# Windowed cross-attention followed by a top-two mixture of low-rank experts

A Trainium2 kernel in raw Bass, and a series of changes to it. Each change is traced through the code, then its result is given.

The kernel runs 32 batches through a software pipeline whose step handles five batches at once, named `later`, `ahead`, `cur`, `prev` and `old`; the first and last steps are peeled and a loop of two steps per trip covers the rest. The sync queue loads inputs and scatters queries and values into the block-diagonal buffers `q_diag` and `v_diag`, and the tensor engine does the projections, scores, weighted sums, transposes and expert products in PSUM. The scalar engine evacuates PSUM and takes exponentials, the vector engine does maxima, sums, transposes and gating, and the GpSimd engine forms low halves and normalises weights. Large float32 operands are split into a high and a low part and multiplied in three passes. Beyond the order of issue in each queue, ordering between instructions comes from counting semaphores; `Batch.count` derives most of their targets from the batch number and the increments per batch.

## The inputs

The reference program's inputs, by name, type and shape:

~~~text
x: float32 [32, 128, 1024]
ctx_4096: float32 [32, 128, 1024]
L0_xattn_Wq: float32 [128, 128]
L0_xattn_bq: float32 [128]
L0_xattn_Wk: float32 [128, 128]
L0_xattn_bk: float32 [128]
L0_xattn_Wv: float32 [128, 128]
L0_xattn_bv: float32 [128]
L0_xattn_Wo: float32 [128, 128]
L0_xattn_bo: float32 [128]
L0_ffn_gate_w: float32 [8, 1024]
L0_ffn_lora_A: float32 [8, 64, 1024]
L0_ffn_lora_B: float32 [8, 1024, 64]
~~~

## The kernel

This version passes the check below.

~~~python
from contextlib import ExitStack
import numpy as np
import concourse.bass as bass
from concourse import mybir
F32 = mybir.dt.float32
F32R = mybir.dt.float32r
BF16 = mybir.dt.bfloat16
U32 = mybir.dt.uint32
ALU = mybir.AluOpType
ACT = mybir.ActivationFunctionType
AX_X = mybir.AxisListType.X
P = 128
T = 1024
BATCHES = 32
HEADS = 8
HD = P // HEADS
WINDOW = 16
PAD_LEFT = WINDOW // 2
QT = 16
KT = 32
TILES = T // QT
CHUNKS = 4
CT = TILES // CHUNKS
CW = CT * KT
HT = TILES // 2
GROUPS = 4
KPAD = T + 2 * PAD_LEFT
BLOCKS = T // KT + 1
VPAD = BLOCKS * KT
STRIDE = KT + QT
PC = CT * STRIDE
PAIRS = 4
HALVES = 2
HALF_P = P // HALVES
PW = P // PAIRS
EXPERTS = 8
RANK = 64
ER = EXPERTS * RANK
FK = T // P
EK = ER // P
HALF = T // 2
ER2 = ER // 2
DW = ER + EXPERTS
D1 = ER2 + EXPERTS
EPS = 1e-5
SCALE = HD ** -0.5
MASKED = -1e30
class Batch:
    def __init__(self, j, c):
        self.j, self.c = j, c
    def count(self, per, k):
        fixed = per * self.c + k
        return fixed if isinstance(self.j, int) and self.j == 0 else self.j * (2 * per) + fixed
    def turn(self, k):
        fixed = 16 * (self.c // 2 + k)
        return fixed if isinstance(self.j, int) and self.j == 0 else self.j * 16 + fixed
    @property
    def parity(self):
        return self.c % 2
    def row(self, eng):
        return self.c if isinstance(self.j, int) and self.j == 0 else eng.snap(self.j * 2 + self.c)
def build(nc, x, ctx, wqkvo, biases, down_w, up_w, ident_in, masks_in, consts_in, out):
    with ExitStack() as stack:
        def sb(name, shape, dt=F32):
            return stack.enter_context(nc.sbuf_tensor(name, shape, dt))
        def psum(name, cols):
            return stack.enter_context(nc.psum_tensor(name, [P, cols], F32))
        def sem(name):
            return stack.enter_context(nc.semaphore(name))
        w_split = sb("w_split", [P, 2, 4 * P], F32R)
        down_split = sb("down_split", [P, 2, FK * DW], F32R)
        up_split = sb("up_split", [P, 2, EK * T], F32R)
        ident = sb("ident", [P, P])
        mask_rows = sb("mask_rows", [P, P], BF16)
        mask_cols = sb("mask_cols", [P, CW], BF16)
        bias = sb("bias", [P, 4])
        bq_scaled = sb("bq_scaled", [P, 1])
        consts = sb("consts", [P, 4 + EXPERTS])
        q_diag = sb("q_diag", [P, 2, HT, HALF_P])
        v_diag = sb("v_diag", [P, EK * T])
        raw = sb("raw", [P, T])
        src_split = sb("src_split", [P, 2, T], F32R)
        resid_pair = sb("resid_pair", [P, 2 * T])
        resid = [resid_pair[:, n * T:(n + 1) * T] for n in range(2)]
        q_xn2 = sb("q_xn2", [P, T])
        k_sb = sb("k_sb", [P, KPAD])
        v_sb = sb("v_sb", [P, VPAD])
        v_t = sb("v_t", [P, PW * BLOCKS])
        prob = sb("prob", [P, 2 * PC])
        prob_t = sb("prob_t", [P, CHUNKS * PC])
        attn = sb("attn", [P, T])
        mid_split = sb("mid_split", [P, 2, T], F32R)
        h_sb = sb("h_sb", [P, ER])
        ht_split = sb("ht_split", [P, 2, ER], F32R)
        row_max = sb("row_max", [P, TILES])
        row_sum = sb("row_sum", [P, TILES])
        row_inv = sb("row_inv", [P, TILES])
        stats = sb("stats", [P, 2, 2, 6])
        moments = sb("moments", [P, 2, 2])
        var_eps = sb("var_eps", [P, 2])
        rstd = sb("rstd", [P, 2])
        shift = sb("shift", [P, 2])
        logits = sb("logits", [P, EXPERTS])
        top = sb("top", [P, 8])
        top_at = sb("top_at", [P, 8], U32)
        top_atf = sb("top_atf", [P, 2])
        gate = sb("gate", [P, 5])
        fences = sb("fences", [P, 3])
        pick = sb("pick", [P, 3, EXPERTS])
        bank_a = psum("bank_a", T)
        bank_b = [psum(f"bank_b{m}", CW) for m in range(CHUNKS)]
        bank_c = psum("bank_c", T)
        small_in = sem("small_in")
        weights_in = [sem(f"weights_in{n}") for n in range(5)]
        weights_hi, weights_lo = sem("weights_hi"), sem("weights_lo")
        masks_ready, bq_ready = sem("masks_ready"), sem("bq_ready")
        pads_zero = sem("pads_zero")
        q_diag_zero, v_diag_zero = sem("q_diag_zero"), sem("v_diag_zero")
        raw_in = sem("raw_in")
        resid_in = [sem("resid_in0"), sem("resid_in1")]
        stored = [sem("stored0"), sem("stored1")]
        q_placed = [sem("q_placed0"), sem("q_placed1")]
        v_placed = sem("v_placed")
        q_done, k_done, v_done = sem("q_done"), sem("k_done"), sem("v_done")
        down_done, pv_done, ht_done = sem("down_done"), sem("pv_done"), sem("ht_done")
        scores_done, o_done = sem("scores_done"), sem("o_done")
        up_done, xt_done = sem("up_done"), sem("xt_done")
        q_out, k_out, v_out = sem("q_out"), sem("k_out"), sem("v_out")
        prob_zero = sem("prob_zero")
        gap_exp, even_out, ht_hi = sem("gap_exp"), sem("even_out"), sem("ht_hi")
        exp_done, xt_hi = sem("exp_done"), sem("xt_hi")
        v_t_done, gate_step, h_done = sem("v_t_done"), sem("gate_step"), sem("h_done")
        attn_done, attn_hi = sem("attn_done"), sem("attn_hi")
        ln1_step, xn_done, xn_hi = sem("ln1_step"), sem("xn_done"), sem("xn_hi")
        ht_lo, max_done, shifted = sem("ht_lo"), sem("max_done"), sem("shifted")
        sum_done, inv_done, prob_t_done = sem("sum_done"), sem("inv_done"), sem("prob_t_done")
        x1_done, ln2_step, xn2_done = sem("x1_done"), sem("ln2_step"), sem("xn2_done")
        ctx_hi, result_done, xt_lo = sem("ctx_hi"), sem("result_done"), sem("xt_lo")
        attn_lo, rstd1, xn_lo = sem("attn_lo"), sem("rstd1"), sem("xn_lo")
        prob_done, rstd2, ctx_lo = sem("prob_done"), sem("rstd2"), sem("ctx_lo")
        def piece(source, buffer, at, parts, lo, hi):
            return source[:, lo:hi], buffer[:, at:at + hi - lo], parts[:, :, lo:hi]
        pieces = (piece(wqkvo, attn, 0, w_split, 0, 4 * P),
                  piece(down_w, prob_t, 2 * DW, down_split, 0, 3 * DW),
                  piece(up_w, v_diag, 0, up_split, 0, EK * T),
                  piece(down_w, prob_t, 0, down_split, 3 * DW, 5 * DW),
                  piece(down_w, resid_pair, 0, down_split, 5 * DW, FK * DW))
        def weights_of(m):
            return prob[:, m % 2 * PC:(m % 2 + 1) * PC].rearrange("p (n j) -> p n j", j=STRIDE)[:, :, 0:KT]
        block = stack.enter_context(nc.Block())
        def steps(eng, step):
            first, tail = 3, 5
            loops = (BATCHES + 2 - first - tail) // 2
            def peeled(i):
                step(*(Batch(0, i + d) if 0 <= i + d < BATCHES else None for d in (2, 1, 0, -1, -2)))
            for i in range(-2, first):
                peeled(i)
            with eng.Fori(0, loops) as j:
                for u in range(2):
                    step(*(Batch(j, first + u + d) for d in (2, 1, 0, -1, -2)))
            for i in range(first + 2 * loops, BATCHES + 2):
                peeled(i)
        @block.sync
        def _(sp):
            def load_piece(n):
                source, buffer, _ = pieces[n]
                sp.dma_start(buffer, source).then_inc(weights_in[n], 16)
            def place_q(half):
                w = QT * HT
                for h in range(HEADS):
                    rows = slice(HD * h, HD * (h + 1))
                    at = HD * h % HALF_P
                    sp.dma_start(q_diag[rows, half, :, at:at + QT],
                                 q_xn2[rows, half * w:(half + 1) * w].rearrange(
                                     "p (n i) -> p n i", i=QT)).then_inc(q_placed[half], 16)
            def place_v():
                blocks = v_diag[:, 0:BLOCKS * HALF_P].rearrange("p (n c) -> p n c", c=HALF_P)
                for g in range(PAIRS):
                    rows = slice(PW * g, PW * (g + 1))
                    at = PW * g % HALF_P
                    sp.dma_start(blocks[rows, :, at:at + PW],
                                 v_t[rows, :].rearrange("p (n c) -> p n c", c=PW)).then_inc(v_placed, 16)
            def constants():
                load_piece(0)
                sp.dma_start(consts[:], consts_in).then_inc(small_in, 16)
                sp.dma_start(bias[:], biases).then_inc(small_in, 16)
                sp.dma_start(prob[:, 0:P + CW], masks_in).then_inc(small_in, 16)
                sp.dma_start(ident[:], ident_in).then_inc(small_in, 16)
            def step(later, ahead, cur, prev, old):
                later_row, ahead_row, prev_row, old_row = (b and b.row(sp) for b in (later, ahead, prev, old))
                if prev:
                    if prev.c >= 2:
                        sp.wait_ge(stored[prev.parity], prev.turn(0))
                    if prev.c <= 1:
                        sp.wait_ge(weights_lo, 5)
                    sp.dma_start(resid[prev.parity], x[prev_row]).then_inc(resid_in[prev.parity], 16)
                if ahead:
                    sp.wait_ge(xn_lo, ahead.count(1, 1))
                    sp.dma_start(raw[:], ctx[ahead_row]).then_inc(raw_in, 16)
                    if ahead.c == 0:
                        load_piece(3)
                        load_piece(4)
                if cur:
                    if cur.c >= 1:
                        sp.wait_ge(pv_done, cur.count(CHUNKS, 0))
                    else:
                        sp.wait_ge(v_diag_zero, 1)
                    sp.wait_ge(v_t_done, cur.count(1, 1))
                    place_v()
                if later:
                    if later.c >= 1:
                        sp.wait_ge(ctx_lo, later.count(1, 0))
                    sp.dma_start(raw[:], x[later_row]).then_inc(raw_in, 16)
                    if later.c == 0:
                        constants()
                        load_piece(1)
                        load_piece(2)
                if ahead:
                    if ahead.c >= 1:
                        sp.wait_ge(scores_done, ahead.count(CHUNKS, -2))
                    else:
                        sp.wait_ge(q_diag_zero, 1)
                    sp.wait_ge(q_out, ahead.count(1, 1))
                    place_q(0)
                    if ahead.c >= 1:
                        sp.wait_ge(scores_done, ahead.count(CHUNKS, 0))
                    place_q(1)
                if old:
                    sp.wait_ge(result_done, old.count(2, 2))
                    sp.dma_start(out[old_row], resid[old.parity]).then_inc(stored[old.parity], 16)
            steps(sp, step)
            sp.wait_ge(stored[0], 16 * (BATCHES // 2))
            sp.wait_ge(stored[1], 16 * (BATCHES // 2))
        @block.tensor
        def _(pe):
            pe.wait_ge(weights_lo, 1)
            pe.wait_ge(masks_ready, 2)
            pe.wait_ge(pads_zero, 5)
            def one_pass(n, dst, st, st_cols, mv, mv_cols, start, stop):
                s, m = ((0, 0), (0, 1), (1, 0))[n]
                return nc.tensor.matmul(dst, st[:, s, st_cols], mv[:, m, mv_cols],
                                        start=start and n == 0, stop=stop and n == 2)
            def product(*operands):
                for n in range(3):
                    last = one_pass(n, *operands)
                return last
            def project_pass(n, bank, which, source):
                half = slice(n // 3 * HALF, (n // 3 + 1) * HALF)
                return one_pass(n % 3, bank[:, half], w_split, slice(which * P, (which + 1) * P),
                                source, half, True, True)
            def tiles(m, s):
                return [(t, m % 2 * CT + t) for t in range(s * CT // GROUPS, (s + 1) * CT // GROUPS)]
            def open_scores(cur, m):
                if m >= 2 or cur.c >= 1:
                    pe.wait_ge(shifted, cur.count(CHUNKS, m - 1))
                nc.tensor.matmul(bank_b[m % 2][:], mask_rows[:], mask_cols[:],
                                 start=True, stop=False, skip_group_check=True)
            def scores_group(m, s):
                for t, n in tiles(m, s):
                    at = (m * CT + t) * QT
                    for z in range(HALVES):
                        rows = slice(z * HALF_P, (z + 1) * HALF_P)
                        last = nc.tensor.matmul(bank_b[m % 2][rows, t * KT:(t + 1) * KT],
                                                q_diag[rows, m // 2, n, :],
                                                k_sb[rows, at:at + KT], start=False,
                                                stop=t == CT - 1, skip_group_check=True)
                if s == GROUPS - 1:
                    last.then_inc(scores_done, 1)
            def weighted_group(m, s):
                for i in ((0, 1, 2), (3, 4), (5, 6), (7, 8))[s]:
                    lo, hi = max(2 * i - 1, 0), min(2 * i + 2, CT)
                    at = m * PC + 2 * i * STRIDE - (2 * i - lo) * KT
                    n = m * CT // 2 + i
                    for z in range(HALVES):
                        rows = slice(z * HALF_P, (z + 1) * HALF_P)
                        last = nc.tensor.matmul(bank_b[2 + m % 2][rows, lo * PW:hi * PW],
                                                v_diag[rows, n * HALF_P:(n + 1) * HALF_P],
                                                prob_t[rows, at:at + (hi - lo) * KT],
                                                start=i == 0, stop=i == CT // 2, skip_group_check=True)
                if s == GROUPS - 1:
                    last.then_inc(pv_done, 1)
            def transposes(bank, source, blocks):
                for f in blocks:
                    last = nc.tensor.transpose(bank[:, f * P:(f + 1) * P],
                                               source[:, f * P:(f + 1) * P], ident[:])
                return last
            def down(n, f):
                lo, hi = ((0, D1), (D1, DW))[n]
                last = product(bank_a[:, n * HALF:n * HALF + hi - lo], mid_split,
                               slice(f * P, (f + 1) * P), down_split,
                               slice(f * DW + lo, f * DW + hi), f == 0, f == FK - 1)
                if f == FK - 1:
                    last.then_inc(down_done, 1)
            def up(n, e):
                last = product(bank_a[:, n * HALF:(n + 1) * HALF], ht_split,
                               slice(e * P, (e + 1) * P), up_split,
                               slice(e * T + n * HALF, e * T + (n + 1) * HALF),
                               e == 0, e == EK - 1)
                if e == EK - 1:
                    last.then_inc(up_done, 1)
            def step(later, ahead, cur, prev, old):
                if cur:
                    pe.wait_ge(k_out, cur.count(1, 1))
                    pe.wait_ge(q_placed[0], cur.count(16 * HEADS, 16 * HEADS))
                for m in range(2):
                    if cur:
                        open_scores(cur, m)
                    for s in range(GROUPS):
                        if cur:
                            scores_group(m, s)
                        if cur and m == 0:
                            if s == 0 and old:
                                pe.wait_ge(x1_done, old.count(2, 2))
                            for n in ((0, 1), (2, 3), (4,), (5,))[s]:
                                last = project_pass(n, bank_c, 2, src_split)
                            if s == GROUPS - 1:
                                last.then_inc(v_done, 1)
                        if m == 1 and s < 2 and old:
                            if s == 0:
                                pe.wait_ge(xn2_done, old.count(1, 1))
                                if old.c >= 1:
                                    pe.wait_ge(result_done, old.count(2, 0))
                            transposes(bank_a, q_xn2, range(4 * s, 4 * s + 4)).then_inc(xt_done, 1)
                if prev:
                    pe.wait_ge(v_placed, prev.count(16 * PAIRS, 16 * PAIRS))
                for m in range(2, CHUNKS):
                    if prev:
                        pe.wait_ge(prob_t_done, prev.count(CHUNKS, m + 1))
                        pe.wait_ge(attn_done, prev.count(CHUNKS, m - 1))
                    for s in range(GROUPS):
                        if m == 2 and ahead:
                            if s == 0:
                                pe.wait_ge(xn_hi, ahead.count(1, 1))
                                pe.wait_ge(xn_lo, ahead.count(1, 1))
                                if cur:
                                    pe.wait_ge(v_out, cur.count(1, 1))
                            for n in ((0, 1), (2,), (3, 4), (5,))[s]:
                                last = project_pass(n, bank_c, 0, src_split)
                            if s == GROUPS - 1:
                                last.then_inc(q_done, 1)
                        if old:
                            if m == 2 and s == 0:
                                pe.wait_ge(xt_hi, old.count(2, 2))
                                pe.wait_ge(xt_lo, old.count(2, 2))
                                if old.c == 0:
                                    pe.wait_ge(weights_lo, 5)
                            down(0, (m - 2) * GROUPS + s)
                        if prev:
                            weighted_group(m, s)
                if cur:
                    pe.wait_ge(q_placed[1], cur.count(16 * HEADS, 16 * HEADS))
                for m in range(2, CHUNKS):
                    if cur:
                        open_scores(cur, m)
                    for s in range(GROUPS):
                        if cur:
                            scores_group(m, s)
                        if m == 2 and old:
                            down(1, 2 * s)
                            down(1, 2 * s + 1)
                if cur:
                    pe.wait_ge(v_placed, cur.count(16 * PAIRS, 16 * PAIRS))
                for m in range(2):
                    if cur:
                        pe.wait_ge(prob_t_done, cur.count(CHUNKS, m + 1))
                        if cur.c >= 1:
                            pe.wait_ge(attn_done, cur.count(CHUNKS, m - 1))
                    for s in range(GROUPS):
                        g = m * GROUPS + s
                        if g < 2 and ahead:
                            if g == 0:
                                pe.wait_ge(ctx_hi, ahead.count(1, 1))
                                pe.wait_ge(ctx_lo, ahead.count(1, 1))
                                pe.wait_ge(q_out, ahead.count(1, 1))
                            for n in range(3 * g, 3 * g + 3):
                                last = project_pass(n, bank_c, 1, src_split)
                            if g == 1:
                                last.then_inc(k_done, 1)
                        if g == 0 and old:
                            pe.wait_ge(h_done, old.count(2, 2))
                            transposes(bank_a, h_sb, range(EK)).then_inc(ht_done, 1)
                        if 3 <= g <= 5 and prev:
                            if g == 3:
                                pe.wait_ge(attn_hi, prev.count(1, 1))
                                pe.wait_ge(attn_lo, prev.count(1, 1))
                                if ahead:
                                    pe.wait_ge(k_out, ahead.count(1, 1))
                                elif cur:
                                    pe.wait_ge(v_out, cur.count(1, 1))
                            for n in (2 * g - 6, 2 * g - 5):
                                last = project_pass(n, bank_c, 3, mid_split)
                                if n % 3 == 2:
                                    last.then_inc(o_done, 1)
                        if old:
                            if g == 2:
                                pe.wait_ge(ht_hi, old.count(1, 1))
                                pe.wait_ge(ht_lo, old.count(1, 1))
                            for n in ((), (), (0,), (1,), (2,), (3,), (4, 5), (6, 7))[g]:
                                up(*divmod(n, EK))
                        if cur:
                            weighted_group(m, s)
            steps(pe, step)
        @block.scalar
        def _(act):
            def split_hi(n):
                _, exact, parts = pieces[n]
                act.wait_ge(weights_in[n], 16)
                nc.scalar.activation(parts[:, 0, :], exact, ACT.Copy).then_inc(weights_hi, 1)
            split_hi(0)
            act.wait_ge(small_in, 16 * 4)
            nc.scalar.activation(mask_rows[:], prob[:, 0:P], ACT.Copy).then_inc(masks_ready, 1)
            nc.scalar.activation(mask_cols[:], prob[:, P:P + CW], ACT.Copy).then_inc(masks_ready, 1)
            nc.scalar.activation(bq_scaled[:], bias[:, 0:1], ACT.Copy, scale=SCALE).then_inc(bq_ready, 1)
            def even_heads(b, m):
                act.wait_ge(pv_done, b.count(CHUNKS, m + 1))
                if m == 0 and b.c >= 1:
                    act.wait_ge(attn_lo, b.count(1, 0))
                src = bank_b[2 + m % 2][:].rearrange("p (n h i) -> p n h i", h=2, i=QT)
                dst = attn[:, m * CT * QT:(m + 1) * CT * QT]
                nc.scalar.activation(dst.rearrange("p (n i) -> p n i", i=QT), src[:, :, 0, :],
                                     ACT.Copy, scale=consts[:, 0:1]).then_inc(even_out, 1)
            def exponentials(cur, m):
                act.wait_ge(shifted, cur.count(CHUNKS, m + 1))
                nc.scalar.activation(weights_of(m), weights_of(m), ACT.Exp).then_inc(exp_done, 1)
            def step(later, ahead, cur, prev, old):
                if cur:
                    act.wait_ge(v_done, cur.count(1, 1))
                    if cur.c >= 1:
                        act.wait_ge(v_t_done, cur.count(1, 0))
                    nc.scalar.activation(v_sb[:, PAD_LEFT:PAD_LEFT + T], bank_c[:], ACT.Identity,
                                         bias=bias[:, 2:3]).then_inc(v_out, 1)
                if old:
                    for n in range(2):
                        act.wait_ge(xt_done, old.count(2, n + 1))
                        if n == 0:
                            act.wait_ge(o_done, old.count(2, 2))
                        half = slice(n * HALF, (n + 1) * HALF)
                        nc.scalar.activation(mid_split[:, 0, half], bank_a[:, half],
                                             ACT.Copy).then_inc(xt_hi, 1)
                if cur:
                    if cur.c == 0:
                        split_hi(3)
                        split_hi(4)
                    exponentials(cur, 0)
                    exponentials(cur, 1)
                if ahead:
                    act.wait_ge(q_done, ahead.count(1, 1))
                    if old:
                        act.wait_ge(xt_done, old.count(2, 2))
                    elif ahead.c >= 1:
                        act.wait_ge(q_placed[0], ahead.count(16 * HEADS, 0))
                        act.wait_ge(q_placed[1], ahead.count(16 * HEADS, 0))
                    if ahead.c == 0:
                        act.wait_ge(bq_ready, 1)
                    nc.scalar.activation(q_xn2[:], bank_c[:], ACT.Identity, bias=bq_scaled[:], scale=SCALE).then_inc(q_out, 1)
                if prev:
                    even_heads(prev, 2)
                if ahead:
                    if ahead.c == 0:
                        split_hi(1)
                        split_hi(2)
                if prev:
                    even_heads(prev, 3)
                if old:
                    act.wait_ge(gate_step, old.count(13, 7))
                    nc.scalar.activation(gate[:, 1:2], gate[:, 0:1], ACT.Exp).then_inc(gap_exp, 1)
                if old:
                    act.wait_ge(ht_done, old.count(1, 1))
                    if old.c >= 1:
                        act.wait_ge(up_done, old.count(2, 0))
                    nc.scalar.activation(ht_split[:, 0, :], bank_a[:, 0:ER], ACT.Copy).then_inc(ht_hi, 1)
                if cur:
                    exponentials(cur, 2)
                if ahead:
                    act.wait_ge(k_done, ahead.count(1, 1))
                    if ahead.c >= 1:
                        act.wait_ge(scores_done, ahead.count(CHUNKS, 0))
                    nc.scalar.activation(k_sb[:, PAD_LEFT:PAD_LEFT + T], bank_c[:], ACT.Identity,
                                         bias=bias[:, 1:2]).then_inc(k_out, 1)
                if cur:
                    exponentials(cur, 3)
                if cur:
                    even_heads(cur, 0)
                if prev:
                    act.wait_ge(ln2_step, prev.count(6, 6))
                    if ahead:
                        act.wait_ge(q_placed[0], ahead.count(16 * HEADS, 16 * HEADS))
                        act.wait_ge(q_placed[1], ahead.count(16 * HEADS, 16 * HEADS))
                    elif old:
                        act.wait_ge(xt_done, old.count(2, 2))
                    nc.scalar.activation(q_xn2[:], resid[prev.parity], ACT.Identity, bias=shift[:, 1:2],
                                         scale=rstd[:, 1:2]).then_inc(xn2_done, 1)
                if later:
                    act.wait_ge(ln1_step, later.count(6, 6))
                    nc.scalar.activation(raw[:], raw[:], ACT.Identity, bias=shift[:, 0:1],
                                         scale=rstd[:, 0:1]).then_inc(xn_done, 1)
                if cur:
                    even_heads(cur, 1)
            steps(act, step)
        @block.vector
        def _(dve):
            def split_lo(n):
                _, exact, parts = pieces[n]
                dve.wait_ge(weights_hi, n + 1)
                nc.vector.tensor_tensor(parts[:, 1, :], exact, parts[:, 0, :].bitcast(F32),
                                        ALU.subtract).then_inc(weights_lo, 1)
            split_lo(0)
            dve.wait_ge(small_in, 16 * 4)
            def fence(semaphore, which):
                nc.vector.memset(fences[:, which:which + 1], 0.0).then_inc(semaphore, 1)
            def layernorm_stats(which, source, semaphore, batch):
                for n in range(2):
                    nc.vector.bn_stats(stats[:, which, n, :],
                                       source[:, n * HALF:(n + 1) * HALF]).then_inc(semaphore, 1)
                dve.wait_ge(semaphore, batch.count(6, 2))
                fence(semaphore, which)
                nc.vector.bn_aggr(moments[:, which, :],
                                  stats[:, which, :, :].rearrange("p a b -> p (a b)")).then_inc(semaphore, 1)
                dve.wait_ge(semaphore, batch.count(6, 4))
                nc.vector.tensor_scalar(var_eps[:, which:which + 1], moments[:, which, 1:2], EPS, None,
                                        ALU.add).then_inc(semaphore, 1)
            def layernorm_shift(which, semaphore, batch):
                nc.vector.scalar_tensor_tensor(shift[:, which:which + 1], moments[:, which, 0:1], -1.0,
                                               rstd[:, which:which + 1], ALU.mult,
                                               ALU.mult).then_inc(semaphore, 1)
            def join_heads(prev, m):
                dve.wait_ge(even_out, prev.count(CHUNKS, m + 1))
                src = bank_b[2 + m % 2][:].rearrange("p (n h i) -> p n h i", h=2, i=QT)
                dst = attn[:, m * CT * QT:(m + 1) * CT * QT].rearrange("p (n i) -> p n i", i=QT)
                nc.vector.scalar_tensor_tensor(dst, src[:, :, 1, :], consts[:, 1:2], dst,
                                               ALU.mult, ALU.add).then_inc(attn_done, 1)
            def choose_experts(old):
                dve.wait_ge(down_done, old.count(2, 1))
                nc.vector.tensor_copy(logits[:], bank_a[:, ER2:D1]).then_inc(gate_step, 1)
                dve.wait_ge(gate_step, old.count(13, 1))
                fence(gate_step, 2)
                nc.vector.max(top[:], logits[:]).then_inc(gate_step, 1)
                dve.wait_ge(gate_step, old.count(13, 3))
                fence(gate_step, 2)
                nc.vector.max_index(top_at[:], top[:], logits[:]).then_inc(gate_step, 1)
                dve.wait_ge(gate_step, old.count(13, 5))
                nc.vector.tensor_copy(top_atf[:], top_at[:, 0:2]).then_inc(gate_step, 1)
                nc.vector.tensor_tensor(gate[:, 0:1], top[:, 1:2], top[:, 0:1],
                                        ALU.subtract).then_inc(gate_step, 1)
                dve.wait_ge(gap_exp, old.count(1, 1))
                nc.vector.tensor_scalar(gate[:, 2:3], gate[:, 1:2], 1.0, None, ALU.add).then_inc(gate_step, 1)
                dve.wait_ge(gate_step, old.count(13, 8))
                nc.vector.reciprocal(gate[:, 3:4], gate[:, 2:3]).then_inc(gate_step, 1)
                dve.wait_ge(gate_step, old.count(13, 9))
                nc.vector.tensor_tensor(gate[:, 4:5], gate[:, 1:2], gate[:, 3:4], ALU.mult).then_inc(gate_step, 1)
                dve.wait_ge(gate_step, old.count(13, 10))
                for n in range(2):
                    nc.vector.tensor_scalar(pick[:, n, :], consts[:, 4:4 + EXPERTS],
                                            top_atf[:, n:n + 1], gate[:, 3 + n:4 + n],
                                            ALU.is_equal, ALU.mult).then_inc(gate_step, 1)
                dve.wait_ge(gate_step, old.count(13, 12))
                nc.vector.tensor_tensor(pick[:, 2, :], pick[:, 0, :], pick[:, 1, :],
                                        ALU.add).then_inc(gate_step, 1)
                dve.wait_ge(gate_step, old.count(13, 13))
            def weigh_experts(old, n):
                experts = slice(n * EXPERTS // 2, (n + 1) * EXPERTS // 2)
                dve.wait_ge(down_done, old.count(2, n + 1))
                if n == 0 and old.c >= 1:
                    dve.wait_ge(ht_done, old.count(1, 0))
                nc.vector.tensor_tensor(
                    h_sb[:, n * ER2:(n + 1) * ER2].rearrange("p (e r) -> p e r", r=RANK),
                    bank_a[:, n * HALF:n * HALF + ER2].rearrange("p (e r) -> p e r", r=RANK),
                    pick[:, 2, experts].unsqueeze(2).broadcast_to([P, EXPERTS // 2, RANK]),
                    ALU.mult).then_inc(h_done, 1)
            def scores_shift(cur, m):
                cols = slice(m * CT, (m + 1) * CT)
                scores = bank_b[m % 2][:].rearrange("p (n j) -> p n j", j=KT)
                dve.wait_ge(scores_done, cur.count(CHUNKS, m + 1))
                nc.vector.tensor_reduce(row_max[:, cols], scores, AX_X, ALU.max).then_inc(max_done, 1)
                dve.wait_ge(max_done, cur.count(CHUNKS, m + 1))
                if m >= 2 or cur.c >= 1:
                    dve.wait_ge(prob_t_done, cur.count(CHUNKS, m - 1))
                else:
                    dve.wait_ge(prob_zero, 1)
                nc.vector.tensor_tensor(weights_of(m), scores,
                                        row_max[:, cols].unsqueeze(2).broadcast_to([P, CT, KT]),
                                        ALU.subtract).then_inc(shifted, 1)
            def weights_sum(cur, m):
                cols = slice(m * CT, (m + 1) * CT)
                dve.wait_ge(exp_done, cur.count(CHUNKS, m + 1))
                nc.vector.tensor_reduce(row_sum[:, cols], weights_of(m), AX_X, ALU.add).then_inc(sum_done, 1)
                dve.wait_ge(sum_done, cur.count(CHUNKS, m + 1))
                if m == 0 and cur.c >= 1:
                    dve.wait_ge(prob_done, cur.count(CHUNKS, 0))
                nc.vector.reciprocal(row_inv[:, cols], row_sum[:, cols]).then_inc(inv_done, 1)
            def weights_transpose(cur, m):
                dve.wait_ge(prob_done, cur.count(CHUNKS, m + 1))
                if cur.c >= 1:
                    dve.wait_ge(pv_done, cur.count(CHUNKS, m - 3))
                nc.vector.transpose(prob_t[:, m * PC:(m + 1) * PC],
                                    prob[:, m % 2 * PC:(m % 2 + 1) * PC]).then_inc(prob_t_done, 1)
            def v_transpose(cur):
                dve.wait_ge(v_out, cur.count(1, 1))
                if cur.c >= 1:
                    dve.wait_ge(v_placed, cur.count(16 * PAIRS, 0))
                nc.vector.transpose(v_t[:].rearrange("p (n c) -> p n c", c=PW),
                                    v_sb[:].rearrange("p (n j) -> p n j", j=KT)).then_inc(v_t_done, 1)
            def add_mixture(old, n):
                y = resid[old.parity][:, n * HALF:(n + 1) * HALF]
                dve.wait_ge(up_done, old.count(2, n + 1))
                nc.vector.tensor_tensor(y, bank_a[:, n * HALF:(n + 1) * HALF], y,
                                        ALU.add).then_inc(result_done, 1)
            def step(later, ahead, cur, prev, old):
                if ahead:
                    dve.wait_ge(xn_done, ahead.count(1, 1))
                    if cur:
                        dve.wait_ge(v_done, cur.count(1, 1))
                    nc.vector.tensor_copy(src_split[:, 0, :], raw[:]).then_inc(xn_hi, 1)
                if prev:
                    join_heads(prev, 1)
                if cur:
                    scores_shift(cur, 0)
                if old:
                    for n in range(2):
                        half = slice(n * HALF, (n + 1) * HALF)
                        dve.wait_ge(xt_hi, old.count(2, n + 1))
                        nc.vector.tensor_tensor(mid_split[:, 1, half], bank_a[:, half],
                                                mid_split[:, 0, half].bitcast(F32),
                                                ALU.subtract).then_inc(xt_lo, 1)
                if cur:
                    if cur.c == 0:
                        split_lo(3)
                    weights_sum(cur, 0)
                    v_transpose(cur)
                    scores_shift(cur, 1)
                    weights_transpose(cur, 0)
                    weights_sum(cur, 1)
                if ahead:
                    dve.wait_ge(raw_in, ahead.count(32, 32))
                    dve.wait_ge(q_done, ahead.count(1, 1))
                    nc.vector.tensor_copy(src_split[:, 0, :], raw[:]).then_inc(ctx_hi, 1)
                    if ahead.c == 0:
                        split_lo(1)
                        split_lo(2)
                if cur:
                    weights_transpose(cur, 1)
                if prev:
                    join_heads(prev, 2)
                if old:
                    choose_experts(old)
                    weigh_experts(old, 0)
                if prev:
                    join_heads(prev, 3)
                if old:
                    weigh_experts(old, 1)
                if prev:
                    dve.wait_ge(attn_done, prev.count(CHUNKS, CHUNKS))
                    if old:
                        dve.wait_ge(down_done, old.count(2, 2))
                    nc.vector.tensor_copy(mid_split[:, 0, :], attn[:]).then_inc(attn_hi, 1)
                if cur:
                    scores_shift(cur, 2)
                if old:
                    dve.wait_ge(ht_hi, old.count(1, 1))
                    nc.vector.tensor_tensor(ht_split[:, 1, :], bank_a[:, 0:ER],
                                            ht_split[:, 0, :].bitcast(F32),
                                            ALU.subtract).then_inc(ht_lo, 1)
                if cur:
                    weights_sum(cur, 2)
                    scores_shift(cur, 3)
                    weights_transpose(cur, 2)
                    weights_sum(cur, 3)
                if prev:
                    x1 = resid[prev.parity]
                    dve.wait_ge(resid_in[prev.parity], prev.turn(1))
                    for n in range(2):
                        half = slice(n * HALF, (n + 1) * HALF)
                        dve.wait_ge(o_done, prev.count(2, n + 1))
                        nc.vector.scalar_tensor_tensor(x1[:, half], bank_c[:, half], bias[:, 3:4],
                                                       x1[:, half], ALU.add,
                                                       ALU.add).then_inc(x1_done, 1)
                    dve.wait_ge(x1_done, prev.count(2, 2))
                    layernorm_stats(1, x1, ln2_step, prev)
                if later:
                    dve.wait_ge(raw_in, later.count(32, 16))
                    layernorm_stats(0, raw, ln1_step, later)
                if prev:
                    dve.wait_ge(rstd2, prev.count(1, 1))
                    layernorm_shift(1, ln2_step, prev)
                if cur:
                    join_heads(cur, 0)
                if later:
                    dve.wait_ge(rstd1, later.count(1, 1))
                    layernorm_shift(0, ln1_step, later)
                if cur:
                    weights_transpose(cur, 3)
                if old:
                    add_mixture(old, 0)
                    add_mixture(old, 1)
                if cur and cur.c == 0:
                    split_lo(4)
            steps(dve, step)
        @block.gpsimd
        def _(pool):
            for padded in (k_sb, v_sb):
                nc.gpsimd.memset(padded[:, 0:PAD_LEFT], 0.0).then_inc(pads_zero, 1)
                nc.gpsimd.memset(padded[:, PAD_LEFT + T:KPAD], 0.0).then_inc(pads_zero, 1)
            nc.gpsimd.memset(v_sb[:, KPAD:VPAD], 0.0).then_inc(pads_zero, 1)
            nc.gpsimd.memset(q_diag[:].rearrange("p a n c -> p (a n c)"), 0.0).then_inc(q_diag_zero, 1)
            pool.wait_ge(small_in, 16 * 4)
            pool.wait_ge(masks_ready, 2)
            nc.gpsimd.memset(prob[:], 0.0).then_inc(prob_zero, 1)
            def weights_norm(cur, m):
                cols = slice(m * CT, (m + 1) * CT)
                pool.wait_ge(inv_done, cur.count(CHUNKS, m + 1))
                nc.gpsimd.tensor_tensor(weights_of(m), weights_of(m), row_inv[:, cols].unsqueeze(2).broadcast_to([P, CT, KT]),
                                        ALU.mult).then_inc(prob_done, 1)
            def step(later, ahead, cur, prev, old):
                if ahead:
                    pool.wait_ge(xn_hi, ahead.count(1, 1))
                    nc.gpsimd.tensor_tensor(src_split[:, 1, :], raw[:], src_split[:, 0, :].bitcast(F32),
                                            ALU.subtract).then_inc(xn_lo, 1)
                if cur:
                    if cur.c == 0:
                        pool.wait_ge(weights_lo, 3)
                        nc.gpsimd.memset(v_diag[:], 0.0).then_inc(v_diag_zero, 1)
                    weights_norm(cur, 0)
                    weights_norm(cur, 1)
                if ahead:
                    pool.wait_ge(ctx_hi, ahead.count(1, 1))
                    nc.gpsimd.tensor_tensor(src_split[:, 1, :], raw[:], src_split[:, 0, :].bitcast(F32),
                                            ALU.subtract).then_inc(ctx_lo, 1)
                if prev:
                    pool.wait_ge(attn_hi, prev.count(1, 1))
                    nc.gpsimd.tensor_tensor(mid_split[:, 1, :], attn[:], mid_split[:, 0, :].bitcast(F32),
                                            ALU.subtract).then_inc(attn_lo, 1)
                if cur:
                    weights_norm(cur, 2)
                if cur:
                    weights_norm(cur, 3)
                if prev:
                    pool.wait_ge(ln2_step, prev.count(6, 5))
                    nc.gpsimd.tensor_tensor(rstd[:, 1:2], var_eps[:, 1:2], consts[:, 2:3],
                                            ALU.pow).then_inc(rstd2, 1)
                if later:
                    pool.wait_ge(ln1_step, later.count(6, 5))
                    nc.gpsimd.tensor_tensor(rstd[:, 0:1], var_eps[:, 0:1], consts[:, 2:3],
                                            ALU.pow).then_inc(rstd1, 1)
            steps(pool, step)
def shape_constants():
    rows = np.arange(P)
    mask_rows = (rows[:, None] == rows[None, :] % QT).astype(np.float32)
    key = np.arange(CW) % KT
    inside = (key[None, :] >= rows[:, None]) & (key[None, :] < rows[:, None] + WINDOW)
    mask_cols = np.where(inside | (rows[:, None] >= QT), 0.0, MASKED).astype(np.float32)
    consts = np.zeros((P, 4 + EXPERTS), np.float32)
    consts[:, 0] = rows // HD % 2 == 0
    consts[:, 1] = rows // HD % 2 == 1
    consts[:, 2] = -0.5
    consts[:, 3] = EPS
    consts[:, 4:] = np.arange(EXPERTS)
    return np.eye(P, dtype=np.float32), np.concatenate([mask_rows, mask_cols], axis=1), consts
def kernel(**inputs):
    import numpy as np
    import concourse.bacc as bacc
    from concourse import mybir
    from concourse.bass_utils import run_bass_kernel_spmd
    a = {k: np.asarray(v) for k, v in inputs.items()}
    x, ctx = a["x"], a["ctx_4096"]
    wqkvo = np.concatenate([a[f"L0_xattn_W{n}"].T for n in "qkvo"], axis=1)
    biases = np.stack([a[f"L0_xattn_b{n}"] for n in "qkvo"], axis=1)
    down = a["L0_ffn_lora_A"].reshape(ER, T)
    down = np.concatenate([down[:ER2], a["L0_ffn_gate_w"], down[ER2:]], axis=0)
    down = down.T.reshape(FK, P, DW).transpose(1, 0, 2).reshape(P, FK * DW)
    up = a["L0_ffn_lora_B"].transpose(0, 2, 1).reshape(EK, P, T).transpose(1, 0, 2).reshape(P, EK * T)
    ident, masks, consts = shape_constants()
    arrays = {
        "x": x, "ctx": ctx, "wqkvo": wqkvo, "biases": biases, "down_w": down, "up_w": up,
        "ident_in": ident, "masks_in": masks, "consts_in": consts,
    }
    arrays = {k: np.ascontiguousarray(v) for k, v in arrays.items()}
    nc = bacc.Bacc("TRN2", target_bir_lowering=False, num_devices=1)
    args = [nc.dram_tensor(k, v.shape, mybir.dt.from_np(v.dtype), kind="ExternalInput").ap()
            for k, v in arrays.items()]
    out = nc.dram_tensor("out", x.shape, mybir.dt.float32, kind="ExternalOutput").ap()
    build(nc, *args, out)
    r = run_bass_kernel_spmd(nc, [arrays], core_ids=[0])
    return r.results[0]["out"]
~~~

## The check

Each version is built for the chip and then run in the instruction-level simulator with its race detector on. The run must end, and the outputs must be finite and agree with the reference within bounds. A version can fail by a data race (a PSUM bank conflict among them), a semaphore race, a deadlock, NaN or inf, wrong values, a read of memory that it has not written, or a refusal by the build. The simulator fills memory that was never written with NaN and refuses most reads of bytes that still belong to an earlier tile.

## Change 1, to the kernel above

~~~diff
--- before.py
+++ after.py
@@ -77,7 +77,7 @@
         bq_scaled = sb("bq_scaled", [P, 1])
         consts = sb("consts", [P, 4 + EXPERTS])
         q_diag = sb("q_diag", [P, 2, HT, HALF_P])
-        v_diag = sb("v_diag", [P, EK * T])
+        v_diag = sb("v_diag", [P, PAIRS * PW * BLOCKS])
         raw = sb("raw", [P, T])
         src_split = sb("src_split", [P, 2, T], F32R)
         resid_pair = sb("resid_pair", [P, 2 * T])
@@ -174,11 +174,10 @@
                                  q_xn2[rows, half * w:(half + 1) * w].rearrange(
                                      "p (n i) -> p n i", i=QT)).then_inc(q_placed[half], 16)
             def place_v():
-                blocks = v_diag[:, 0:BLOCKS * HALF_P].rearrange("p (n c) -> p n c", c=HALF_P)
+                blocks = v_diag[:].rearrange("p (n c) -> p n c", c=P)
                 for g in range(PAIRS):
                     rows = slice(PW * g, PW * (g + 1))
-                    at = PW * g % HALF_P
-                    sp.dma_start(blocks[rows, :, at:at + PW],
+                    sp.dma_start(blocks[rows, :, PW * g:PW * (g + 1)],
                                  v_t[rows, :].rearrange("p (n c) -> p n c", c=PW)).then_inc(v_placed, 16)
             def constants():
                 load_piece(0)
@@ -271,12 +270,10 @@
                     lo, hi = max(2 * i - 1, 0), min(2 * i + 2, CT)
                     at = m * PC + 2 * i * STRIDE - (2 * i - lo) * KT
                     n = m * CT // 2 + i
-                    for z in range(HALVES):
-                        rows = slice(z * HALF_P, (z + 1) * HALF_P)
-                        last = nc.tensor.matmul(bank_b[2 + m % 2][rows, lo * PW:hi * PW],
-                                                v_diag[rows, n * HALF_P:(n + 1) * HALF_P],
-                                                prob_t[rows, at:at + (hi - lo) * KT],
-                                                start=i == 0, stop=i == CT // 2, skip_group_check=True)
+                    last = nc.tensor.matmul(bank_b[2 + m % 2][:, lo * PW:hi * PW],
+                                            v_diag[:, n * P:(n + 1) * P],
+                                            prob_t[:, at:at + (hi - lo) * KT],
+                                            start=i == 0, stop=i == CT // 2, skip_group_check=True)
                 if s == GROUPS - 1:
                     last.then_inc(pv_done, 1)
             def transposes(bank, source, blocks):
@@ -328,6 +325,8 @@
                         pe.wait_ge(prob_t_done, prev.count(CHUNKS, m + 1))
                         pe.wait_ge(attn_done, prev.count(CHUNKS, m - 1))
                     for s in range(GROUPS):
+                        if prev:
+                            weighted_group(m, s)
                         if m == 2 and ahead:
                             if s == 0:
                                 pe.wait_ge(xn_hi, ahead.count(1, 1))
@@ -345,8 +344,6 @@
                                 if old.c == 0:
                                     pe.wait_ge(weights_lo, 5)
                             down(0, (m - 2) * GROUPS + s)
-                        if prev:
-                            weighted_group(m, s)
                 if cur:
                     pe.wait_ge(q_placed[1], cur.count(16 * HEADS, 16 * HEADS))
                 for m in range(2, CHUNKS):
@@ -366,6 +363,8 @@
                         if cur.c >= 1:
                             pe.wait_ge(attn_done, cur.count(CHUNKS, m - 1))
                     for s in range(GROUPS):
+                        if cur:
+                            weighted_group(m, s)
                         g = m * GROUPS + s
                         if g < 2 and ahead:
                             if g == 0:
@@ -397,8 +396,6 @@
                                 pe.wait_ge(ht_lo, old.count(1, 1))
                             for n in ((), (), (0,), (1,), (2,), (3,), (4, 5), (6, 7))[g]:
                                 up(*divmod(n, EK))
-                        if cur:
-                            weighted_group(m, s)
             steps(pe, step)
         @block.scalar
         def _(act):
~~~

The change widens `v_diag` to full 128-column blocks, replaces the two half-partition matmuls of `weighted_group` by one, and calls it earlier within each group. Two things are to be checked: whether every `v_diag` element outside the blocks that `place_v` writes is zero when read, and whether the waits ahead of the moved `weighted_group` calls still cover `prob_t`, `v_diag` and `bank_b`.

`v_diag` has 4 × 32 × 33 = 4224 columns, 33 blocks of 128. `nc.gpsimd.memset(v_diag[:], 0.0)` covers them all, behind `weights_lo` 3, when the staged `up_w` has been split. `place_v` waits for `v_diag_zero` in batch 0 and writes rows 32g to 32g + 31, columns 32g to 32g + 31 of each block, the same places in every batch. Nothing writes elsewhere afterwards, so the off-diagonal elements stay zero. The block index `n` is 8m + i, at most 32.

The waits for `v_placed` (4 transfers × 16 = 64 per batch), `prob_t_done` and `attn_done` all stand before `for s in range(GROUPS)`, in both loops. Each moved call is still behind them. For `prev` and `m` 2, `attn_done` 4c + 1 means chunk 0 has left `bank_b[2]`; for `cur` and `m` 0, 4c - 1 means chunk 2 of the batch before has. The matmuls now overtaken write only `bank_a` and `bank_c`. `start=i == 0` clears all four quadrants once per chunk, and `pv_done` still rises once per chunk.

Verdict: it passes the check.

Result: the version passed the check.

## Change 2, on top of change 1

~~~diff
--- before.py
+++ after.py
@@ -30,8 +30,6 @@
 STRIDE = KT + QT
 PC = CT * STRIDE
 PAIRS = 4
-HALVES = 2
-HALF_P = P // HALVES
 PW = P // PAIRS
 EXPERTS = 8
 RANK = 64
@@ -76,7 +74,7 @@
         bias = sb("bias", [P, 4])
         bq_scaled = sb("bq_scaled", [P, 1])
         consts = sb("consts", [P, 4 + EXPERTS])
-        q_diag = sb("q_diag", [P, 2, HT, HALF_P])
+        q_diag = sb("q_diag", [P, 2, HEADS * QT * HT])
         v_diag = sb("v_diag", [P, PAIRS * PW * BLOCKS])
         raw = sb("raw", [P, T])
         src_split = sb("src_split", [P, 2, T], F32R)
@@ -169,10 +167,8 @@
                 w = QT * HT
                 for h in range(HEADS):
                     rows = slice(HD * h, HD * (h + 1))
-                    at = HD * h % HALF_P
-                    sp.dma_start(q_diag[rows, half, :, at:at + QT],
-                                 q_xn2[rows, half * w:(half + 1) * w].rearrange(
-                                     "p (n i) -> p n i", i=QT)).then_inc(q_placed[half], 16)
+                    sp.dma_start(q_diag[rows, half, h * w:(h + 1) * w],
+                                 q_xn2[rows, half * w:(half + 1) * w]).then_inc(q_placed[half], 16)
             def place_v():
                 blocks = v_diag[:].rearrange("p (n c) -> p n c", c=P)
                 for g in range(PAIRS):
@@ -257,12 +253,10 @@
             def scores_group(m, s):
                 for t, n in tiles(m, s):
                     at = (m * CT + t) * QT
-                    for z in range(HALVES):
-                        rows = slice(z * HALF_P, (z + 1) * HALF_P)
-                        last = nc.tensor.matmul(bank_b[m % 2][rows, t * KT:(t + 1) * KT],
-                                                q_diag[rows, m // 2, n, :],
-                                                k_sb[rows, at:at + KT], start=False,
-                                                stop=t == CT - 1, skip_group_check=True)
+                    last = nc.tensor.matmul(bank_b[m % 2][:, t * KT:(t + 1) * KT],
+                                            q_diag[:, m // 2, n:n + (P - 1) * HT + 1:HT],
+                                            k_sb[:, at:at + KT], start=False,
+                                            stop=t == CT - 1, skip_group_check=True)
                 if s == GROUPS - 1:
                     last.then_inc(scores_done, 1)
             def weighted_group(m, s):
@@ -297,6 +291,13 @@
                     last.then_inc(up_done, 1)
             def step(later, ahead, cur, prev, old):
                 if cur:
+                    if old:
+                        pe.wait_ge(x1_done, old.count(2, 2))
+                    else:
+                        pe.wait_ge(k_out, cur.count(1, 1))
+                    for n in range(6):
+                        last = project_pass(n, bank_c, 2, src_split)
+                    last.then_inc(v_done, 1)
                     pe.wait_ge(k_out, cur.count(1, 1))
                     pe.wait_ge(q_placed[0], cur.count(16 * HEADS, 16 * HEADS))
                 for m in range(2):
@@ -305,19 +306,12 @@
                     for s in range(GROUPS):
                         if cur:
                             scores_group(m, s)
-                        if cur and m == 0:
-                            if s == 0 and old:
-                                pe.wait_ge(x1_done, old.count(2, 2))
-                            for n in ((0, 1), (2, 3), (4,), (5,))[s]:
-                                last = project_pass(n, bank_c, 2, src_split)
-                            if s == GROUPS - 1:
-                                last.then_inc(v_done, 1)
-                        if m == 1 and s < 2 and old:
-                            if s == 0:
-                                pe.wait_ge(xn2_done, old.count(1, 1))
-                                if old.c >= 1:
-                                    pe.wait_ge(result_done, old.count(2, 0))
-                            transposes(bank_a, q_xn2, range(4 * s, 4 * s + 4)).then_inc(xt_done, 1)
+                        if m == 1 and s == 1 and old:
+                            pe.wait_ge(xn2_done, old.count(1, 1))
+                            if old.c >= 1:
+                                pe.wait_ge(result_done, old.count(2, 0))
+                            transposes(bank_a, q_xn2, range(0, 4)).then_inc(xt_done, 1)
+                            transposes(bank_a, q_xn2, range(4, FK)).then_inc(xt_done, 1)
                 if prev:
                     pe.wait_ge(v_placed, prev.count(16 * PAIRS, 16 * PAIRS))
                 for m in range(2, CHUNKS):
@@ -620,6 +614,7 @@
                                                 mid_split[:, 0, half].bitcast(F32),
                                                 ALU.subtract).then_inc(xt_lo, 1)
                 if cur:
+                    scores_shift(cur, 0)
                     if cur.c == 0:
                         split_lo(3)
                     weights_sum(cur, 0)
@@ -698,7 +693,7 @@
                 nc.gpsimd.memset(padded[:, 0:PAD_LEFT], 0.0).then_inc(pads_zero, 1)
                 nc.gpsimd.memset(padded[:, PAD_LEFT + T:KPAD], 0.0).then_inc(pads_zero, 1)
             nc.gpsimd.memset(v_sb[:, KPAD:VPAD], 0.0).then_inc(pads_zero, 1)
-            nc.gpsimd.memset(q_diag[:].rearrange("p a n c -> p (a n c)"), 0.0).then_inc(q_diag_zero, 1)
+            nc.gpsimd.memset(q_diag[:].rearrange("p a n -> p (a n)"), 0.0).then_inc(q_diag_zero, 1)
             pool.wait_ge(small_in, 16 * 4)
             pool.wait_ge(masks_ready, 2)
             nc.gpsimd.memset(prob[:], 0.0).then_inc(prob_zero, 1)
~~~

The change stores `q_diag` head by head, reads it with stride `HT` in full-height score matmuls, moves the V projection and transposes, and adds a `scores_shift(cur, 0)` call. Two things are to be checked: whether the column order `place_q` copies from `q_xn2` matches the strided read in `scores_group`, and whether `max_done` and `shifted` advance per batch as their waiters count them.

`place_q` copies 512 columns of `q_xn2` per head in their own order, so query 16n + i of a half lands at offset 16n + i of the head's block. `scores_group` takes column 32k + n with k = 16h + i, which is offset 32i + n. For n = 0 and i = 1 it reads query 32 where query 1 belongs. The scores are wrong, which only the comparison of outputs can show.

`scores_shift(cur, 0)` is now called twice per step, since the call after `join_heads(prev, 1)` stays. `max_done` and `shifted` rise by 5 per batch, while the waiters count 4.

In batch 0 there is no `old`, so the second call follows the first directly. Its wait for `scores_done` 1 is already met, and its `tensor_reduce` writes `row_max[:, 0:16]`. The first call's subtraction reads those columns. The vector engine has waited for `max_done` 1, which covers the first reduce, but for no `shifted`, so nothing orders the write after that read. The second subtraction also rewrites `weights_of(0)` after `shifted` 1 has released `exponentials(cur, 0)`.

Verdict: it fails with a data race.

Result: the version failed with a data race.

~~~text
RaceCondition: Single-core race (core 0)
WRITE(row_max) without proper synchronization with prior op READ(row_max) which is DVE instruction #20, but this WRITE is only synchronized with DVE instructions through #19.
Prior Instruction I-2886 : DVE TensorTensor wait:S[prob_zero]>=1 out=[dt.float32@prob_set:[[1536, 128], [48, 16], [1, 32]]] in=[dt.float32@bank_b0_set:[[512, 128], [1, 512]], dt.float32@row_max_set:[[64, 128], [1, 16], [0, 32]]] op=AluOpType.subtract  update:S[shifted]++1
Current Instruction I-2888 : DVE TensorReduce wait:S[scores_done]>=1 out=[dt.float32@row_max_set:[[64, 128], [1, 16]]] in=[dt.float32@bank_b0_set:[[512, 128], [32, 16], [1, 32]]] op=AluOpType.max axis=AxisListType.X  update:S[max_done]++1
~~~

## Change 3, on top of change 1

~~~diff
--- before.py
+++ after.py
@@ -610,8 +610,6 @@
                     nc.vector.tensor_copy(src_split[:, 0, :], raw[:]).then_inc(xn_hi, 1)
                 if prev:
                     join_heads(prev, 1)
-                if cur:
-                    scores_shift(cur, 0)
                 if old:
                     for n in range(2):
                         half = slice(n * HALF, (n + 1) * HALF)
~~~

The change removes the vector engine's `scores_shift(cur, 0)` call, which stood between `join_heads(prev, 1)` and the subtraction that writes the low half of `mid_split`. Two things are to be checked: whether `shifted` and `max_done` still reach the counts that `exponentials`, `open_scores` and `scores_shift` wait for, and whether `weights_of(0)` holds the shifted scores of chunk 0 before `exponentials` reads it.

Only `scores_shift` increments `shifted` and `max_done`. The calls left are those for chunks 1, 2 and 3, so each semaphore rises by 3 per batch against waits that count 4. In batch 0, `exponentials(cur, 0)` waits for `shifted` 1 with the count at 0.

The vector engine passes `split_lo(3)`, because `split_hi(3)` stands ahead of the exponentials on the scalar engine. It then reaches `weights_sum(cur, 0)`, which waits for `exp_done` 1. `exp_done` comes from `exponentials(cur, 0)`, which needs `shifted` 1. The next source of `shifted` is `scores_shift(cur, 1)`, behind `weights_sum(cur, 0)` in the vector queue. The circle is closed. `open_scores(cur, 2)` waits for `shifted` 1 and `weights_norm(cur, 0)` for `inv_done` 1, so the tensor and GpSimd engines stop too. The shortfall of `max_done` inside `scores_shift(cur, 1)` is never reached.

`weights_of(0)` lies in `prob[:, 0:768]` and holds only the zeros of the `prob` memset. No shifted score of chunk 0 is ever put there, and the exponential that would read it never starts.

Verdict: it deadlocks.

Result: the version deadlocked.

~~~text
DeadlockException: Deadlock detected!
simulate(): machine quiescent with 60 timeline(s) still parked — deadlock:
  core 0 I-2960: parked on SemWait { wait: SyncWait { sync_type: semaphore, id: 150, ant_name: Some("shifted"), wait_mode: sem_ge_imm, wait_value: Some(1), wait_reg: None }, receive_overhead_ns: 8 }
  core 0 I-2962: parked on DeviceAcquire { device: Engine { engine: Activation, component: WAIT_STAGE }, role: OTHER, parts: DeviceParts { mask: 65535, mode: 0 } }
  core 0 I-2965: parked on DeviceAcquire { device: Engine { engine: Activation, component: WAIT_STAGE }, role: OTHER, parts: DeviceParts { mask: 65535, mode: 0 } }
  core 0 I-3395: parked on SemWait { wait: SyncWait { sync_type: semaphore, id: 138, ant_name: Some("exp_done"), wait_mode: sem_ge_imm, wait_value: Some(1), wait_reg: None }, receive_overhead_ns: 7 }
[cut]
~~~

## Change 4, on top of change 1

~~~diff
--- before.py
+++ after.py
@@ -30,8 +30,6 @@
 STRIDE = KT + QT
 PC = CT * STRIDE
 PAIRS = 4
-HALVES = 2
-HALF_P = P // HALVES
 PW = P // PAIRS
 EXPERTS = 8
 RANK = 64
@@ -76,7 +74,7 @@
         bias = sb("bias", [P, 4])
         bq_scaled = sb("bq_scaled", [P, 1])
         consts = sb("consts", [P, 4 + EXPERTS])
-        q_diag = sb("q_diag", [P, 2, HT, HALF_P])
+        q_diag = sb("q_diag", [P, 2, HEADS * QT * HT])
         v_diag = sb("v_diag", [P, PAIRS * PW * BLOCKS])
         raw = sb("raw", [P, T])
         src_split = sb("src_split", [P, 2, T], F32R)
@@ -169,10 +167,8 @@
                 w = QT * HT
                 for h in range(HEADS):
                     rows = slice(HD * h, HD * (h + 1))
-                    at = HD * h % HALF_P
-                    sp.dma_start(q_diag[rows, half, :, at:at + QT],
-                                 q_xn2[rows, half * w:(half + 1) * w].rearrange(
-                                     "p (n i) -> p n i", i=QT)).then_inc(q_placed[half], 16)
+                    sp.dma_start(q_diag[rows, half, h * w:(h + 1) * w],
+                                 q_xn2[rows, half * w:(half + 1) * w]).then_inc(q_placed[half], 16)
             def place_v():
                 blocks = v_diag[:].rearrange("p (n c) -> p n c", c=P)
                 for g in range(PAIRS):
@@ -257,12 +253,10 @@
             def scores_group(m, s):
                 for t, n in tiles(m, s):
                     at = (m * CT + t) * QT
-                    for z in range(HALVES):
-                        rows = slice(z * HALF_P, (z + 1) * HALF_P)
-                        last = nc.tensor.matmul(bank_b[m % 2][rows, t * KT:(t + 1) * KT],
-                                                q_diag[rows, m // 2, n, :],
-                                                k_sb[rows, at:at + KT], start=False,
-                                                stop=t == CT - 1, skip_group_check=True)
+                    last = nc.tensor.matmul(bank_b[m % 2][:, t * KT:(t + 1) * KT],
+                                            q_diag[:, m // 2, n:n + (P - 1) * HT + 1:HT],
+                                            k_sb[:, at:at + KT], start=False,
+                                            stop=t == CT - 1, skip_group_check=True)
                 if s == GROUPS - 1:
                     last.then_inc(scores_done, 1)
             def weighted_group(m, s):
@@ -297,6 +291,13 @@
                     last.then_inc(up_done, 1)
             def step(later, ahead, cur, prev, old):
                 if cur:
+                    if old:
+                        pe.wait_ge(x1_done, old.count(2, 2))
+                    else:
+                        pe.wait_ge(k_out, cur.count(1, 1))
+                    for n in range(6):
+                        last = project_pass(n, bank_c, 2, src_split)
+                    last.then_inc(v_done, 1)
                     pe.wait_ge(k_out, cur.count(1, 1))
                     pe.wait_ge(q_placed[0], cur.count(16 * HEADS, 16 * HEADS))
                 for m in range(2):
@@ -305,19 +306,12 @@
                     for s in range(GROUPS):
                         if cur:
                             scores_group(m, s)
-                        if cur and m == 0:
-                            if s == 0 and old:
-                                pe.wait_ge(x1_done, old.count(2, 2))
-                            for n in ((0, 1), (2, 3), (4,), (5,))[s]:
-                                last = project_pass(n, bank_c, 2, src_split)
-                            if s == GROUPS - 1:
-                                last.then_inc(v_done, 1)
-                        if m == 1 and s < 2 and old:
-                            if s == 0:
-                                pe.wait_ge(xn2_done, old.count(1, 1))
-                                if old.c >= 1:
-                                    pe.wait_ge(result_done, old.count(2, 0))
-                            transposes(bank_a, q_xn2, range(4 * s, 4 * s + 4)).then_inc(xt_done, 1)
+                        if m == 1 and s == 1 and old:
+                            pe.wait_ge(xn2_done, old.count(1, 1))
+                            if old.c >= 1:
+                                pe.wait_ge(result_done, old.count(2, 0))
+                            transposes(bank_a, q_xn2, range(0, 4)).then_inc(xt_done, 1)
+                            transposes(bank_a, q_xn2, range(4, FK)).then_inc(xt_done, 1)
                 if prev:
                     pe.wait_ge(v_placed, prev.count(16 * PAIRS, 16 * PAIRS))
                 for m in range(2, CHUNKS):
@@ -449,7 +443,9 @@
                         act.wait_ge(q_placed[1], ahead.count(16 * HEADS, 0))
                     if ahead.c == 0:
                         act.wait_ge(bq_ready, 1)
-                    nc.scalar.activation(q_xn2[:], bank_c[:], ACT.Identity, bias=bq_scaled[:], scale=SCALE).then_inc(q_out, 1)
+                    nc.scalar.activation(q_xn2[:].rearrange("p (h i n) -> p h n i", h=2, n=HT),
+                                         bank_c[:].rearrange("p (h n i) -> p h n i", h=2, i=QT),
+                                         ACT.Identity, bias=bq_scaled[:], scale=SCALE).then_inc(q_out, 1)
                 if prev:
                     even_heads(prev, 2)
                 if ahead:
@@ -610,8 +606,6 @@
                     nc.vector.tensor_copy(src_split[:, 0, :], raw[:]).then_inc(xn_hi, 1)
                 if prev:
                     join_heads(prev, 1)
-                if cur:
-                    scores_shift(cur, 0)
                 if old:
                     for n in range(2):
                         half = slice(n * HALF, (n + 1) * HALF)
@@ -620,6 +614,7 @@
                                                 mid_split[:, 0, half].bitcast(F32),
                                                 ALU.subtract).then_inc(xt_lo, 1)
                 if cur:
+                    scores_shift(cur, 0)
                     if cur.c == 0:
                         split_lo(3)
                     weights_sum(cur, 0)
@@ -698,7 +693,7 @@
                 nc.gpsimd.memset(padded[:, 0:PAD_LEFT], 0.0).then_inc(pads_zero, 1)
                 nc.gpsimd.memset(padded[:, PAD_LEFT + T:KPAD], 0.0).then_inc(pads_zero, 1)
             nc.gpsimd.memset(v_sb[:, KPAD:VPAD], 0.0).then_inc(pads_zero, 1)
-            nc.gpsimd.memset(q_diag[:].rearrange("p a n c -> p (a n c)"), 0.0).then_inc(q_diag_zero, 1)
+            nc.gpsimd.memset(q_diag[:].rearrange("p a n -> p (a n)"), 0.0).then_inc(q_diag_zero, 1)
             pool.wait_ge(small_in, 16 * 4)
             pool.wait_ge(masks_ready, 2)
             nc.gpsimd.memset(prob[:], 0.0).then_inc(prob_zero, 1)
~~~

The change stores `q_diag` head by head for strided full-height score matmuls, permutes the query write to `q_xn2`, and moves the V projection, transposes and `scores_shift(cur, 0)`. Two things are to be checked: whether the vector engine's `xt_hi` wait ahead of `scores_shift(cur, 0)` can always be met, and whether the column order from `q_xn2` through `place_q` matches the read in `scores_group`.

`xt_hi` rises on the scalar engine after `xt_done`, which the two `transposes` calls raise at `m == 1`, `s == 1`. Before them the tensor engine waits for `x1_done`, `xn2_done`, `result_done`, `k_out` and `q_placed[0]`, all produced by work of the step before. `open_scores` adds `shifted` 4c - 1 and 4c, increments of batch c - 1, whose shifts stand earlier in the vector queue. The scalar engine's own waits need `v_done` from the head passes and the earlier `v_t_done` and `o_done`. None needs `scores_shift(cur, 0)`, so the `xt_hi` wait is always met. The V passes find `bank_c` free: `x1_done` follows its last read, or `k_out` does where there is no `old`.

The activation reads query 16n + i of a half from `bank_c` and writes it to column 32i + n of that half of `q_xn2`. `place_q` copies 512 columns in order to offset 512h. `scores_group` reads n + 32k with k = 16h + i, which is 512h + 32i + n. The orders agree, and the memset keeps the other heads' rows at zero.

Verdict: it passes the check.

Result: the version passed the check.
